# A change to a kernel

A Trainium2 kernel in raw Bass. Each change is traced through the code before it is run; then its result is given, and at the end why.

## The inputs

From the reference program:

~~~python
kernel_name = 'mk_gps_d1_gnn_r8_5b1157'
~~~

The reference program's inputs, by name, type and shape:

~~~text
x: float32 [1250, 768]
src: int32 [40000]
dst: int32 [40000]
edge_type_3: int32 [40000]
L0_gnn_W1: float32 [3, 768, 768]
L0_gnn_q1: float32 [768, 4]
L0_gnn_k1: float32 [768, 4]
L0_gnn_b1: float32 [768]
L0_gnn_W2: float32 [3, 768, 768]
L0_gnn_q2: float32 [768, 1]
L0_gnn_k2: float32 [768, 1]
L0_gnn_b2: float32 [768]
L0_mix_W_qkv: float32 [768, 2304]
L0_mix_b_qkv: float32 [2304]
L0_mix_W_out: float32 [768, 768]
L0_mix_b_out: float32 [768]
L0_ffn_weight_t: int8 [768, 768]
L0_ffn_bias: float32 [768]
~~~

## The kernel

This version passes the check below. Parts that the changes do not touch are left out, as marked.

~~~python
from contextlib import ExitStack
import concourse.bass as bass
from concourse import mybir
F32 = mybir.dt.float32
F16 = mybir.dt.float16
BF16 = mybir.dt.bfloat16
I32 = mybir.dt.int32
I8 = mybir.dt.int8
U16 = mybir.dt.uint16
ALU = mybir.AluOpType
ACT = mybir.ActivationFunctionType
AX = mybir.AxisListType
ds = bass.ds
P = 128
N = 1250
D = 768
E = 40000
R = 3
H = 4
HD = D // H
K6 = D // P
NB = -(-N // P)
NPAD = NB * P
TAIL = N - (NB - 1) * P
WD = 42
WK = WD * R
NW = -(-N // WD)
ND = NW * WD
DB = 3 * WD
NDB = ND // DB
DTAIL = N - (NDB - 1) * DB
ET = 125
NT = E // ET
NP = NT // 2
CW = 384
# ... lines 36 to 41 stand in the diff
BIG = -1e30
GW = 2 * DB
NG = ND // GW
M2_0 = 1
KEEP = 12800
WT_TILES = 2 * R * K6
PW = 25
OHS = 4
MAGIC = 12582912.0
def build(nc, x, src, dst, et, W1, q1, k1, b1, W2, q2, k2, b2, Wqkv, bqkv, Wo, bo, wf, bf, W1t, W2t, out):
    ctx = ExitStack()
    with ctx:
        def sem(name):
            return ctx.enter_context(nc.semaphore(name))
        base = 16512
        used = [base]
        def keep(name, shape, dt, size):
            n = size
            for s in shape[1:]:
                n *= s
            t = nc.alloc_sbuf_tensor_at(name, shape, dt, offset=used[0])
            used[0] += -(-n // 32) * 32
            return t
        def place(name, shape, dt, offset):
            return nc.alloc_sbuf_tensor_at(name, shape, dt, offset=base + KEEP + -(-offset // 32) * 32)
        ident = keep("ident", [P, P], F32, 4)
        ident16 = keep("ident16", [P, P], F16, 2)
        iota_s = keep("iota_s", [P, ND], F16, 2)
        iota_k = keep("iota_k", [P, WK], F16, 2)
        neg_w = keep("neg_w", [P, NW], F32, 4)
        kcol = keep("kcol", [P, NB, R * H], F32, 4)
        kcol_leak = keep("kcol_leak", [P, NB, R * H], F32, 4)
        mkt = keep("mkt", [P, H, NW], F32, 4)
        stat = keep("stat", [P, 2, 2, 6], F32, 4)
        mv = keep("mv", [P, 2, 2], F32, 4)
        rstd = keep("rstd", [P, 2, 1], F32, 4)
# ... lines 78 to 83 stand in the diff
        zm = keep("zm", [P, K6, 2 * K6], F32, 4)
        wqk_hi = keep("wqk_hi", [P, K6, 2 * R * H], F16, 2)
        wqk_lo = keep("wqk_lo", [P, K6, 2 * R * H], F16, 2)
        wqk2_hi = keep("wqk2_hi", [P, K6, 2 * R], F16, 2)
        wqk2_lo = keep("wqk2_lo", [P, K6, 2 * R], F16, 2)
        keyT = keep("keyT", [P, 2 * NT], F32, 4)
        srcT = keep("srcT", [P, 2 * NT], F32, 4)
        assert used[0] <= base + KEEP, used
        xt_hi = place("xt_hi", [P, K6, NPAD], F16, 0)
        xt_lo = place("xt_lo", [P, K6, NPAD], F16, 15360)
        wst = [place(f"wst{j}", [P, K6, CW], F32, 30720 + 9216 * j) for j in range(2)]
        w_hi = [place(f"w_hi{j}", [P, K6, CW], F16, 49152 + 4608 * j) for j in range(2)]
        w_lo = [place(f"w_lo{j}", [P, K6, CW], F16, 58368 + 4608 * j) for j in range(2)]
        X = place("X", [P, NB, D], F32, 67584)
        KF = place("KF", [P, NB, D], F32, 98304)
        V = place("V", [P, NB, K6, P + 1], F32, 129024)
        QF = place("QF", [P, K6, NPAD], F32, 159984)
        xn = [place(f"xn{j}", [P, D], F32, 159984 + 3072 * j) for j in range(2)]
        ev_t = [place(f"ev_t{j}", [P, CW], F32, 166400 + 1536 * j) for j in range(2)]
        ev_m = [place(f"ev_m{j}", [P, CW], F32, 169600 + 1536 * j) for j in range(2)]
        yt_hi = place("yt_hi", [P, K6, NPAD], F16, 98304)
        yt_lo = place("yt_lo", [P, K6, NPAD], F16, 98304 + 15360)
# ... lines 106 to 124 left out
        CT = place("CT", [P, NB, R, ND], U16, 124160)
# ... lines 126 to 159 left out
        he = place("he", [P, NDB, HD + 1], F32, 53760)
        he_z = place("he_z", [P, NDB, 1], F32, 123296)
        he_m = place("he_m", [P, NDB, HD], F32, 61536)
        he_e = place("he_e", [P, NDB, HD], F32, 115616)
        b1_bc = place("b1_bc", [P, D], F32, 69216)
        x2 = [place(f"x2_{r}", [P, NB, XR2], F16, (70784, 0, 30784)[r]) for r in range(R)]
        qb2 = [place(f"qb2_{j}", [P, 2, R, GW], F32, 101568 + 6048 * j) for j in range(2)]
        v2 = [place(f"v2_{j}", [P, GW], F32, 113664 + 1024 * j) for j in range(2)]
        p2 = [place(f"p2_{j}", [P, GW], F32, 115712 + 1024 * j) for j in range(2)]
        ph2 = [place(f"ph2_{j}", [P, GW + 4], F16, 117760 + 512 * j) for j in range(2)]
        pl2 = [place(f"pl2_{j}", [P, GW + 4], F16, 118784 + 512 * j) for j in range(2)]
        ot = [place(f"ot{j}", [P, D], F32, (67712, 119808)[j]) for j in range(2)]
        ac = [place(f"ac{j}", [P, D], F32, 61568 + 3072 * j) for j in range(2)]
        oz = [place(f"oz{j}", [P, 2], F32, 122880 + 32 * j) for j in range(2)]
# ... lines 174 to 178 left out
        al_2 = place("al_2", [32, R, 1, WD], F32, 117888)
        al2_2 = place("al2_2", [32, R, 1, WD], F32, 118400)
        mx_2 = place("mx_2", [32, 1, WD], F32, 118912)
# ... lines 182 to 195 stand in the diff
            return nc.dram_tensor(name, shape, dt, kind="Internal").ap()
        acc_d = scratch("acc_d", (NPAD, D), F32)
        xr_d = scratch("xr_d", (H, R, NB, P, 2 * HD), F16)
        x2_d = scratch("x2_d", (R, NB, P, 2 * D), F16)
# ... lines 200 to 202 left out
        tab_d = scratch("tab_d", (1, 4 * 32), I32)
        tq_d = scratch("tq_d", (2, R * H, ND), F32)
        tq2_d = scratch("tq2_d", (2, R, ND), F32)
        h_d = scratch("h_d", (ND, D), F32)
        y_d = scratch("y_d", (ND, D), F32)
        def sub(t, i):
            v = t[:, ds(i, 1)]
            if len(v.shape) == 2:
                return v
            names = "abcd"[:len(v.shape) - 2]
            return v.rearrange(f"p o {' '.join(names)} -> p (o {names[0]}) {' '.join(names[1:])}")
# ... lines 214 to 217 left out
        mv_done = sem("mv_done")
        vare_done = sem("vare_done")
        rstd_done = sem("rstd_done")
# ... lines 221 to 287 left out
        v_step = sem("v_step")
        x_done = sem("x_done")
        p_done = sem("p_done")
        phi_done = sem("phi_done")
        plo_done = sem("plo_done")
        mm_done = sem("mm_done")
# ... lines 294 to 307 left out
        q2b_in = [sem(f"q2b_in{j}") for j in range(2)]
        ac_in = [sem(f"ac_in{j}") for j in range(2)]
        o_step = sem("o_step")
# ... lines 311 to 324 stand in the diff
            out += [Wo[:, c * CW:(c + 1) * CW] for c in range(2)]
            out += [W1[r, :, c * CW:(c + 1) * CW] for r in range(R) for c in range(2)]
            return [w.rearrange("(k p) n -> p k n", p=P) for w in out]
# ... lines 328 to 373 left out
        def load_h(sp, hf):
            sp.dma_start(hn[hf][0:DB, :, :], h_d[:, hf * CW:(hf + 1) * CW].rearrange("(b p) n -> p b n", p=DB)).then_inc(hn_in[hf], 16)
        def store_x2(sp, m, i, j):
            r, hf = m // 2, m % 2
            sp.dma_start(x2_d[r, ds(i, 1), :, :].rearrange("o p (s n) -> p (o s) n", s=2)[:, :, hf * CW:(hf + 1) * CW],
                         ev2[j][:, :, :]).then_inc(ev_out[j], 16)
        def load_q2(sp, g):
            sp.dma_start(qb2[g % 2][:, :, :, :].rearrange("p s r d -> p (s r) d"),
                         tq2_d[:, :, g * GW:(g + 1) * GW].rearrange("s r d -> (s r) d").unsqueeze(0).to_broadcast([P, 2 * R, GW])
                         ).then_inc(q2b_in[g % 2], 16)
        def store_y(sp, g):
            for b in range(2):
                sp.wait_ge(o_step, 8 * g + 4 * b + 4)
# ... lines 387 to 394 stand in the diff
            for a, arr in enumerate((src, dst, et)):
                rows = arr.rearrange("(t e) -> t e", e=ET)
                sp.dma_start(e_int[:, 0:2, a, :], rows[0:2 * P, :].rearrange("(c p) e -> p c e", p=P)).then_inc(e_in, 16)
                sp.dma_start(e_int[0:NT - 2 * P, 2, a, :], rows[2 * P:NT, :]).then_inc(e_in, 16)
            sp.wait_ge(consts_done, 1)
            sp.dma_start(X[:, 0:NB - 1, :], x[0:(NB - 1) * P, :].rearrange("(b p) d -> p b d", p=P)).then_inc(x_in, 16)
            sp.dma_start(X[0:TAIL, NB - 1, :], x[(NB - 1) * P:N, :]).then_inc(x_in, 16)
            sp.dma_start(bk_bc[:, :], bqkv[D:3 * D].unsqueeze(0).to_broadcast([P, 2 * D])).then_inc(bias_in, 16)
            sp.dma_start(bq_col[:, :], bqkv[0:D].rearrange("(k p) -> p k", p=P), allow_slow_non_contiguous=True).then_inc(bias_in, 16)
            sp.dma_start(bsum[:, :], bo.unsqueeze(0).to_broadcast([P, D])).then_inc(bias_in, 16)
            sp.dma_start(b2_bc0[:, :], b2.unsqueeze(0).to_broadcast([P, D])).then_inc(bias_in, 16)
# ... lines 406 to 440 left out
            for r in range(R):
                rows = kq_d[R * H + r * H:R * H + (r + 1) * H, 0:ND]
# ... lines 443 to 514 left out
            for m in range(2 * R):
                if 2 <= m + 2 < 2 * R:
                    weights_load2(m + 2)
                if m == M2_0 + 3:
                    for j in range(2):
                        sp.wait_ge(ev_out[j], 16 * (R * NB + m * NB // 2) + 16)
                    sp.dma_start(x2[0][:, :, 0:2 * D], x2_d[0].rearrange("b p n -> p b n")).then_inc(x2_in[0], 16)
                with sp.Fori(0, NB // 2) as ii:
                    if M2_0 <= m < M2_0 + 3:
                        for jw in range(2):
                            w = 2 * (NB // 2 * (m - M2_0) + ii) + jw
                            sp.wait_ge(mk2_step, 2 * w + 1)
                            sp.dma_start(mb2[jw][0:WK, :], mb_d[ds(w, 1), :, :].rearrange("o p n -> (o p) n")).then_inc(mb_in[jw], 16)
# ... lines 528 to 539 left out
            for r in range(1, R):
                sp.dma_start(x2[r][:, :, 0:2 * D], x2_d[r].rearrange("b p n -> p b n")).then_inc(x2_in[r], 16)
            for g in range(NG):
                if g >= 2:
                    sp.wait_ge(v_step, V2_0 + 2 * (g - 1) * R * NB)
                    load_q2(sp, g)
                if g >= 1:
                    sp.wait_ge(o_step, 8 * g)
                for b in range(2):
# ... lines 549 to 568 stand in the diff
            pool.memset(ident[:, :], 0.0)
# ... lines 570 to 576 stand in the diff
                               pattern=[[-1, P]], channel_multiplier=1).then_inc(consts_done, 1)
            pool.wait_ge(consts_done, 3)
            pool.tensor_copy(ident16[:, :], ident[:, :]).then_inc(consts_done, 1)
            pool.iota(wlo[:, :], [[WK - 1, 2]], base=0, channel_multiplier=WK, allow_small_or_imprecise_dtypes=True)
            pool.iota(tix[:, 0, :].rearrange("p (t u) -> p t u", u=2), [[1, NP], [0, 2]], base=1, channel_multiplier=0, allow_small_or_imprecise_dtypes=True)
            pool.iota(tix[:, 1, :].rearrange("p (t u) -> p t u", u=2), [[1, NP], [0, 2]], base=1000, channel_multiplier=0, allow_small_or_imprecise_dtypes=True)
            pool.affine_select(out=ltri[:, :], in_=ones[0:32, 0:32], compare_op=ALU.is_gt, fill=0.0, base=0,
                               pattern=[[1, 32]], channel_multiplier=-1).then_inc(e_const, 1)
            def w_lo_part(c):
                pool.wait_ge(w_hi_done, c + 1)
# ... lines 587 to 600 stand in the diff
            w_lo_part(3)
            pool.iota(iota_s[:, :], [[1, ND]], base=0, channel_multiplier=0, allow_small_or_imprecise_dtypes=True)
            pool.iota(iota_k[:, :], [[1, WK]], base=0, channel_multiplier=0, allow_small_or_imprecise_dtypes=True)
            pool.iota(neg_w[:, :], [[-WK, NW]], base=0, channel_multiplier=0, allow_small_or_imprecise_dtypes=True).then_inc(consts_done, 1)
            pool.wait_ge(bias_in, 64)
            pool.tensor_tensor(bsum[:, :], bsum[:, :], b2_bc0[:, :], ALU.add).then_inc(xb_done, 1)
# ... lines 607 to 609 left out
            with pool.Fori(0, NB) as i:
                pool.tensor_tensor(sub(X, i), sub(X, i), bsum[:, :], ALU.add).then_inc(xb_done, 1)
# ... lines 612 to 614 left out
            for n in range(K6 * NRG):
                g, p6 = n // K6, n % K6
                pool.wait_ge(y_hi, n + 1)
                pool.tensor_tensor(yt_lo[:, p6, g * RG:(g + 1) * RG], yv[n % 2][:, :], yt_hi[:, p6, g * RG:(g + 1) * RG],
                                   ALU.subtract).then_inc(y_lo, 1)
# ... lines 620 to 622 left out
            pool.memset(CT[:, NB - 1, :, :], 0).then_inc(ct_clear, 1)
# ... lines 624 to 630 left out
            for h in range(H):
                for r in range(R):
                    with pool.Fori(0, NB // 2) as ss:
                        for j in range(2):
                            n = (h * R + r) * NB + 2 * ss + j
                            pool.wait_ge(phi_done, n + 1)
                            pool.wait_ge(mm_done, n + 1)
                            pool.tensor_tensor(pl[j][:, 0:ND], pf[j][:, :], ph[j][:, 0:ND], ALU.subtract).then_inc(plo_done, 1)
            pool.wait_ge(mm_done, H * R * NB + 2)
# ... lines 640 to 645 left out
            pool.memset(x2[0][:, :, 2 * D:2 * D + 1], 1.0)
            for j in range(2):
                pool.memset(ph2[j][:, GW:GW + 4], 0.0)
                pool.memset(pl2[j][:, GW:GW + 4], 0.0).then_inc(one_done, 1)
            pool.wait_ge(g_done, 18 * NB)
            for r in range(1, R):
                pool.memset(x2[r][:, :, 2 * D:2 * D + 1], 1.0).then_inc(one_done, 1)
            for g in range(NG):
                for r in range(R):
                    with pool.Fori(0, NB // 2) as ss:
                        for j in range(2):
                            n = H * R * NB + (g * R + r) * NB + 2 * ss + j
# ... lines 658 to 671 stand in the diff
                act.wait_ge(w_in[c % 2], 16 * (c // 2 + 1))
                if c >= 2:
                    weights_free(act, c - 2)
                act.activation(w_hi[c % 2][:, :, :], wst[c % 2][:, :, :], ACT.Copy).then_inc(w_hi_done, 1)
            w_hi_part(0)
            w_hi_part(1)
            with act.Fori(0, NB // 2) as ii:
                for j in range(2):
                    for hf in range(2):
                        n = 2 * (2 * ii + j) + hf
                        act.wait_ge(tr_done, n + 1)
                        act.activation(xt_hi[:, 3 * hf:3 * hf + 3, ds((2 * ii + j) * P, P)],
                                       ps[:, 2 * j + hf, 0:3 * P].rearrange("p (k n) -> p k n", k=3), ACT.Copy).then_inc(th_done, 1)
            for c in range(2):
                with act.Fori(0, NB // 2) as ii:
                    for j in range(2):
# ... lines 688 to 692 left out
                        act.activation(ev_m[j][:, :], ev_m[j][:, :], ACT.Exp, scale=-1.0).then_inc(kv_e, 1)
# ... lines 694 to 740 left out
            for p0, p1, chunk in w1_segments():
                with act.Fori(p0, p1) as wi:
                    for jw in range(2):
# ... lines 744 to 752 left out
                        for g in range(3):
# ... lines 754 to 757 left out
                            else:
                                rows = ND - (NB - 1) * P
# ... lines 760 to 812 left out
            def ht_hi(hf):
                with act.Fori(0, NDB // 2) as ii:
                    for j in range(2):
                        n = hf * NDB + 2 * ii + j
                        act.wait_ge(tr_done, 2 * NB + n + 1)
                        act.activation(xt_hi[:, 3 * hf:3 * hf + 3, ds((2 * ii + j) * DB, DB)],
                                       ps[:, j, 0:3 * DB].rearrange("p (k n) -> p k n", k=3), ACT.Copy).then_inc(th_done, 1)
# ... lines 820 to 823 left out
            for g in range(NRG):
                act.wait_ge(kr_done, NRG + g + 1)
                act.activation(kq2[:, g * RG:(g + 1) * RG], ps[0:2 * R, g, 0:RG], ACT.Copy).then_inc(kr_out, 1)
            act.wait_ge(kc_free, 2)
            act.activation(kcol_leak[:, :, 0:R], kcol[:, :, 0:R], ACT.Copy, scale=0.2).then_inc(kl_done, 1)
            w_hi_part(C_2 + 1)
            for m in range(2 * R):
                with act.Fori(0, NB // 2) as ii:
                    for j in range(2):
                        n = (2 * R + m) * NB + 2 * ii + j
                        act.wait_ge(ev_out[j], 16 * ((2 * R + m) * NB // 2 + ii) + 16)
                        act.wait_ge(g_done, 6 * NB + n + 1)
# ... lines 836 to 857 stand in the diff
            dve.sem_inc(g_free, 2)
            dve.sem_inc(q_free, 4)
            dve.sem_inc(y_lo, 2)
# ... lines 861 to 869 left out
            dve.scalar_tensor_tensor(e_key[:, 0:2, :], e_flt[:, 0:2, 1, :], 3.0, e_flt[:, 0:2, 2, :], ALU.mult, ALU.add)
            dve.scalar_tensor_tensor(e_key[0:rest, 2, :], e_flt[0:rest, 2, 1, :], 3.0, e_flt[0:rest, 2, 2, :], ALU.mult, ALU.add).then_inc(e_step, 1)
            dve.wait_ge(e_step, 2)
            for c, rows in enumerate((P, P, rest)):
                for m, op in enumerate((ALU.min, ALU.max)):
                    last = dve.tensor_reduce(tmm[0:rows, c, m:m + 1], e_key[0:rows, c, :], AX.X, op)
            last.then_inc(e_step, 1)
            dve.wait_ge(e_step, 3)
            dve.wait_ge(consts_done, 2)
            for c, rows in enumerate((P, P, rest)):
                for m in range(2):
                    last = dve.tensor_scalar(tbc[0:rows, c, m, :], ones[0:rows, 0:32], tmm[0:rows, c, m:m + 1], None, ALU.mult)
            last.then_inc(e_step, 1)
# ... lines 883 to 891 left out
            dve.scalar_tensor_tensor(ovl[:, :], srow[:, 1, :], wlo[:, 0:1], wrk[:, :], ALU.is_ge, ALU.mult).then_inc(e_row, 1)
            dve.wait_ge(e_row, 3)
            dve.scalar_tensor_tensor(srow[:, 0, :], ovl[:, :], -1000.0, tix[:, 1, :], ALU.mult, ALU.add)
            dve.tensor_tensor(srow[:, 1, :], ovl[:, :], tix[:, 0, :], ALU.mult).then_inc(e_row, 1)
            dve.wait_ge(e_row, 4)
            dve.tensor_reduce(tab[:, 3:4], srow[:, 0, :], AX.X, ALU.min)
            dve.tensor_reduce(tab[:, 4:5], srow[:, 1, :], AX.X, ALU.max).then_inc(e_row, 1)
# ... lines 899 to 901 left out
            dve.tensor_tensor(tab[:, 5:6], tab[:, 4:5], tab[:, 0:1], ALU.subtract).then_inc(e_base, 1)
            dve.wait_ge(e_base, 2)
            dve.tensor_scalar(tab[:, 1:2], tab[:, 5:6], 2.0, None, ALU.max).then_inc(e_row, 1)
            dve.wait_ge(e_tr, 2)
            dve.tensor_copy(tab[:, 2:3], ps[0:32, 4, 0:1]).then_inc(e_base, 1)
            dve.wait_ge(e_base, 3)
# ... lines 908 to 919 stand in the diff
                                  ps[:, 2 * j + hf, 0:3 * P].rearrange("p (k n) -> p k n", k=3),
# ... lines 921 to 927 stand in the diff
                    dve.wait_ge(tl_done, 2 * i + 2)
                    dve.tensor_scalar(xn[j][:, :], sub(X, i), mv[:, j, 0:1], rstd[:, j, :], ALU.subtract, ALU.mult).then_inc(ln_done, 1)
                for j in range(2):
# ... lines 931 to 934 left out
            for c in range(2):
                with dve.Fori(0, NB // 2) as ii:
                    for j in range(2):
# ... lines 938 to 940 left out
                        dve.tensor_tensor(ev_t[j][:, :], ps[:, 6 + j, 0:CW], bk_bc[:, c * CW:(c + 1) * CW], ALU.add).then_inc(g_free, 1)
                    for j in range(2):
                        n = c * NB + 2 * ii + j
                        dve.wait_ge(kv_e, n + 1)
                        dve.scalar_tensor_tensor(sub(KF, 2 * ii + j)[:, c * CW:(c + 1) * CW], ev_t[j][:, :], 0.0, ev_m[j][:, :],
                                                 ALU.max, ALU.add).then_inc(kv_out, 1)
            for c in range(2):
                with dve.Fori(0, NB // 2) as ii:
                    for j in range(2):
# ... lines 950 to 952 left out
                        dve.tensor_tensor(sub(V, i)[:, 3 * c:3 * c + 3, 0:P], ps[:, 6 + j, 0:CW].rearrange("p (k n) -> p k n", k=3),
                                          bk_bc[:, D + c * CW:D + (c + 1) * CW].rearrange("p (k n) -> p k n", k=3), ALU.add).then_inc(g_free, 1)
# ... lines 955 to 960 left out
            for p6 in range(K6):
                o = p6 % 3 * (P + 1)
                for hf in range(2):
                    h0, h1 = 64 * hf, 64 * hf + 64
                    dve.tensor_copy(kvd[h0:h1, p6, h0:h1], ps[h0:h1, 4 + p6 // 3, o + h0:o + h1])
                    last = dve.tensor_copy(zm[h0:h1, p6, 2 * p6 + hf:2 * p6 + hf + 1], ps[h0:h1, 4 + p6 // 3, o + P:o + P + 1])
# ... lines 967 to 1100 left out
            def head_z(h):
                if h == 0:
                    dve.wait_ge(b1_in, 16)
                for q, (b0, b_end) in enumerate(PARTS):
# ... lines 1105 to 1111 left out
                    for b in range(b0, b_end):
                        last = dve.scalar_tensor_tensor(he_m[0:DB, b, :], he[0:DB, b, 0:HD], he_z[0:DB, b, :], b1_bc[0:DB, h * HD:(h + 1) * HD],
# ... lines 1114 to 1158 left out
            dve.tensor_copy(kcol[:, :, 0:R], ps[:, 4, 0:NB * 2 * R].rearrange("p (i n) -> p i n", i=NB)[:, :, R:2 * R]).then_inc(kc_free, 1)
            dve.sem_inc(mk2_step, 4)
            for m in range(2 * R):
                if m == M2_0:
                    dve.wait_ge(k2_in, 48)
                with dve.Fori(0, NB // 2) as ii:
                    for j in range(2):
                        dve.wait_ge(xr_hi, (2 * R + m) * NB + 2 * ii + j + 1)
                        dve.tensor_tensor(ev2[j][:, 0, :], ps[:, 6 + j, 0:CW], ev2[j][:, 1, :], ALU.subtract).then_inc(g_free, 1)
                    if M2_0 <= m < M2_0 + 3:
                        for jw in range(2):
# ... lines 1170 to 1173 left out
                            dve.tensor_tensor_reduce(out=tt_junk2[jw][0:WK, :], in0=mb2[jw][0:WK, :], in1=kbc2[0:WK, :], scale=1.0, scalar=2 * BIG,
                                                     op0=ALU.add, op1=ALU.max, accum_out=mk2[jw][0:WK, :]).then_inc(mk2_step, 1)
                            dve.wait_ge(mk2_step, 2 * w + 5)
                            dve.tensor_copy(mkt[0:WK, 0, ds(w, 1)], mk2[jw][0:WK, :]).then_inc(mk2_step, 1)
                if m == 2 * R - 2:
                    softmax_tables(14, 1, 2, q2_in, 16, mr2, qr2, al_2, al2_2, mx_2, mx2_2, tq2)
            def group_out(g):
                dve.wait_ge(mm_done, H * R * NB + (g + 1) * R * NB + 2)
                for b in range(2):
# ... lines 1183 to 1243 stand in the diff
            pe.wait_ge(e_step, 4)
            for c, rows in enumerate((P, P, NT - 2 * P)):
                o = slice(c * P, c * P + rows)
                pe.transpose(ps[0:ET, 4, o], e_key[0:rows, c, :], ident[0:rows, 0:rows])
                pe.transpose(ps[0:ET, 5, o], e_flt[0:rows, c, 0, :], ident[0:rows, 0:rows])
                for m in range(2):
                    last = pe.transpose(ps[0:32, 6 + m, o], tbc[0:rows, c, m, :], ident[0:rows, 0:rows])
            last.then_inc(e_tr, 1)
# ... lines 1252 to 1254 left out
            with pe.Fori(0, NB // 2) as ii:
                for j in range(2):
                    i = 2 * ii + j
                    pe.wait_ge(ln_done, i + 1)
                    for hf in range(2):
                        pe.wait_ge(tl_done, 2 * i + hf + 1)
                        for k in range(3):
                            last = pe.transpose(ps[:, 2 * j + hf, k * P:(k + 1) * P], xn[j][:, (3 * hf + k) * P:(3 * hf + k + 1) * P], ident[:, :])
                        last.then_inc(tr_done, 1)
            def product(c, t_hi, t_lo, i, bank):
                hi, lo = w_hi[c % 2], w_lo[c % 2]
                for k in range(K6):
# ... lines 1267 to 1269 left out
                    last = pe.matmul(ps[:, bank, 0:CW], a_lo, hi[:, k, :], start=False, stop=(k == K6 - 1))
# ... lines 1271 to 1281 left out
            for p6 in range(K6):
                o = p6 % 3 * (P + 1)
                for b in range(NB):
                    rows = P if b < NB - 1 else TAIL
                    last = pe.matmul(ps[:, 4 + p6 // 3, o:o + P + 1], KF[0:rows, b, p6 * P:(p6 + 1) * P], V[0:rows, b, p6, :],
# ... lines 1287 to 1289 left out
            def wq_tile(t):
                r, nb = t // K6 % R, t % K6
                pe.wait_ge(wt_in[t % 3], 16 * (t // 3 + 1))
                for k in range(K6):
# ... lines 1294 to 1299 left out
                    last = pe.matmul(o, wt[t % 3][:, k * P:(k + 1) * P], q, start=(t % (WT_TILES // 2) == 0 and k == 0), stop=(nb == K6 - 1),
                                     skip_group_check=True)
                last.then_inc(wt_used, 1)
            for c in range(2):
                cc = C_Q + c
                pe.wait_ge(w_lo_done, cc + 1)
                for fb in range(3):
                    for k in range(K6):
                        w_h, w_l = w_hi[cc % 2][:, k, fb * P:(fb + 1) * P], w_lo[cc % 2][:, k, fb * P:(fb + 1) * P]
                        for step, (w, t) in enumerate(((w_h, xt_hi), (w_h, xt_lo), (w_l, xt_hi))):
                            for g in range(NRG):
# ... lines 1311 to 1313 left out
                                last = pe.matmul(ps[:, g, 0:RG], w, t[:, k, g * RG:(g + 1) * RG], start=(k == 0 and step == 0),
# ... lines 1315 to 1325 left out
            for g in range(NRG):
                for p6 in range(K6):
                    last = pe.matmul(ps[0:2 * K6, g, 0:RG], zm[:, p6, :], QF[:, p6, g * RG:(g + 1) * RG], start=(p6 == 0), stop=(p6 == K6 - 1))
# ... lines 1329 to 1341 left out
            def node_columns(hi, lo, n):
                for i in range(NB):
                    o = ps[:, 4, i * n:(i + 1) * n]
                    for k in range(K6):
# ... lines 1346 to 1348 left out
                        last = pe.matmul(o, a_lo, hi[:, k, :], start=False, stop=(k == K6 - 1), skip_group_check=True)
                last.then_inc(kc_done, 1)
            def node_rows(hi, lo, n):
                for g in range(NRG):
                    for k in range(K6):
                        for step, (w, t) in enumerate(((hi, xt_hi), (hi, xt_lo), (lo, xt_hi))):
                            last = pe.matmul(ps[0:n, g, 0:RG], w[:, k, :], t[:, k, g * RG:(g + 1) * RG], start=(k == 0 and step == 0),
# ... lines 1356 to 1370 left out
            def count_window(w, count, first):
                def tile(jj, start, stop):
                    pe.wait_ge(oh_rdy, first + jj + 1)
                    for u in range(2):
                        slot = (first + jj) % (OHS // 2) * 2 + u
                        for q in range(3):
                            last = pe.matmul(ps[:, q, 0:ND // 3], oh_k[0:ET, ds(slot, 1), :].rearrange("p o n -> p (o n)"),
# ... lines 1378 to 1385 left out
            for p0, p1, chunk in w1_segments():
# ... lines 1387 to 1389 left out
                with pe.Fori(p0, p1) as wi:
                    _, count, first = window(pe, 2 * wi, False)
                    for jw in range(2):
# ... lines 1393 to 1401 left out
                        for g in range(3):
                            pe.wait_ge(ct_done, 3 * w + g + 1)
                            for i in range(4 * g, min(4 * g + 4, NB)):
                                n = min(P, ND - i * P)
                                last = pe.transpose(ps[0:n, 3 + g, (i - 4 * g) * WK:(i - 4 * g + 1) * WK], c_row[0:WK, i * P:i * P + n], ident[0:WK, 0:WK])
# ... lines 1407 to 1415 left out
            for h in range(H):
                last = pe.transpose(ps[0:NW, 0, h * WK:(h + 1) * WK], mkt[0:WK, h, :], ident[0:WK, 0:WK])
# ... lines 1418 to 1420 left out
            def unit_products(n, h, r, s, j, first):
                rows = xrh[h % 2][:, r, :, :]
# ... lines 1423 to 1431 left out
                for b in range(NDB):
                    mm = pe.matmul(out[b], pl[j][:, b * DB:b * DB + P], hi, start=False, stop=False, skip_group_check=True)
# ... lines 1434 to 1445 left out
            for hf in range(2):
                pe.wait_ge(hn_in[hf], 16)
                for b in range(NDB):
                    pe.wait_ge(tl_done, 2 * NB + hf * NDB + b + 3)
                    for k in range(3):
                        last = pe.transpose(ps[:, b % 2, k * DB:(k + 1) * DB], hn[hf][0:DB, b, k * P:(k + 1) * P], ident[0:DB, 0:DB])
# ... lines 1452 to 1469 left out
            def unit_products2(g, r, s, j, first):
                rows = x2[r]
                def cols(a, b):
                    return rows[:, ds(s, 1), a:b].rearrange("p o n -> p (o n)")
                for b in range(2):
                    bank = 4 * (g % 2) + 2 * b
                    p_hi, p_lo = ph2[j][:, b * DB:b * DB + P], pl2[j][:, b * DB:b * DB + P]
                    for p, off, n1 in ((p_hi, D, 1), (p_hi, 0, 0), (p_lo, D, 1)):
                        start = first and p is p_hi and n1 == 1
                        pe.matmul(ps[:, bank, 0:CW], p, cols(off, off + CW), start=start, stop=False, skip_group_check=True)
                        mm = pe.matmul(ps[:, bank + 1, 0:CW + n1], p, cols(off + CW, off + D + n1), start=start, stop=False, skip_group_check=True)
                mm.then_inc(mm_done, 1)
            for g in range(NG):
                if g >= 2:
                    pe.wait_ge(o_step, 8 * (g - 1))
                if g == 1:
                    pe.wait_ge(g_free, 18 * NB + 2)
                for r in range(R):
# ... lines 1488 to 1492 left out
                    for s in range(2 if r == 0 else 0):
                        pe.wait_ge(plo_done, n0 + s + 3)
                        unit_products2(g, r, s, s, s == 0)
                    with pe.Fori(1 if r == 0 else 0, NB // 2) as ss:
                        for j in range(2):
# ... lines 1498 to 1504 stand in the diff
                if b >= 2:
# ... lines 1506 to 1520 stand in the diff
            ffn_product(NDB - 1)
_INS = ["x", "src", "dst", "edge_type_3", "L0_gnn_W1", "L0_gnn_q1", "L0_gnn_k1", "L0_gnn_b1", "L0_gnn_W2", "L0_gnn_q2",
        "L0_gnn_k2", "L0_gnn_b2", "L0_mix_W_qkv", "L0_mix_b_qkv", "L0_mix_W_out", "L0_mix_b_out", "L0_ffn_weight_t",
# ... lines 1524 to 1546 left out
~~~

## The check

Each version is built for the chip and then run in the instruction-level simulator with its race detector on. The run must end, and the outputs must be finite and agree with the reference within bounds. A version can fail by a data race, a semaphore race, a deadlock, NaN or inf, wrong values, a read of memory that it has not written, or a refusal by the build. The simulator fills memory that was never written with NaN and refuses most reads of bytes that still belong to an earlier tile.

## Change 1, to the kernel above

~~~diff
--- before.py
+++ after.py
@@ -36,6 +36,7 @@
 XH = 2 * HD + 2
 XR2 = 2 * D + 2
 V2_0 = 3 * H * R * NB // 2
+U2 = H * R * NB
 PARTS = ((0, 6), (6, NDB))
 NRG = 4
 RG = NPAD // NRG
@@ -78,6 +79,8 @@
         bq_col = keep("bq_col", [P, K6], F32, 4)
         cst = keep("cst", [P, 4], F32, 4)
         vare = keep("vare", [P, 2, 1], F32, 4)
+        fmv = keep("fmv", [P, NDB, 2], F32, 4)
+        frstd = keep("frstd", [P, NDB, 1], F32, 4)
         tick = keep("tick", [P, 2], F32, 4)
         ones = keep("ones", [P, P], F32, 4)
         tabrow = keep("tabrow", [1, 4 * 32], I32, 4)
@@ -182,14 +185,13 @@
         mx2_2 = place("mx2_2", [32, 1, WD], F32, 119104)
         tq2 = place("tq2", [32, 2, R, WD], F32, 119296)
         mk2 = [place(f"mk2_{j}", [P, 1], F32, 120320 + 32 * j) for j in range(2)]
-        wf8 = place("wf8", [P, K6, D // 4], I32, 0)
-        wf16 = place("wf16", [P, K6, D], F16, 4608)
-        bf_bc = place("bf_bc", [P, D], F32, 13824)
-        fx = [place(f"fx{j}", [P, D], F32, 16896 + 3072 * j) for j in range(2)]
-        fn = [place(f"fn{j}", [P, D], F32, 23040 + 3072 * j) for j in range(2)]
-        fq = [place(f"fq{j}", [P, D], F16, 29184 + 1536 * j) for j in range(2)]
-        fqt = [place(f"fqt{j}", [P, K6, P], F16, 32256 + 1536 * j) for j in range(2)]
-        fo = [place(f"fo{j}", [P, D], F32, 35328 + 3072 * j) for j in range(2)]
+        fx = place("fx", [P, NDB, D], F32, 70784)
+        wf16 = place("wf16", [P, K6, D], F16, 0)
+        bf_bc = place("bf_bc", [P, D], F32, 9216)
+        fn = [place(f"fn{j}", [P, D], F32, 12288 + 3072 * j) for j in range(2)]
+        fq = [place(f"fq{b}", [P, D], F16, 18432 + 1536 * b + 64 * (b >= NDB - 2)) for b in range(NDB)]
+        wf8 = place("wf8", [P, K6, D // 4], I32, 26112)
+        fqt = [place(f"fqt{j}", [P, K6, P], F16, 33856 + 1536 * j) for j in range(2)]
         ps = ctx.enter_context(nc.psum_tensor("ps", [P, 8, 512], F32))
         ps16 = ps[:, :, :].bitcast(F16)
         def scratch(name, shape, dt):
@@ -311,14 +313,15 @@
         ot_out = [sem(f"ot_out{j}") for j in range(2)]
         wf_in = sem("wf_in")
         wf_done = sem("wf_done")
-        fx_in = [sem(f"fx_in{j}") for j in range(2)]
+        fx_in = sem("fx_in")
         f_step = sem("f_step")
+        fq_done = sem("fq_done")
         f_tr = sem("f_tr")
         f_cp = sem("f_cp")
         f_mm = sem("f_mm")
+        fb_done = sem("fb_done")
         f_out = sem("f_out")
-        fo_done = sem("fo_done")
-        fo_st = [sem(f"fo_st{j}") for j in range(2)]
+        fo_st = sem("fo_st")
         def chunks():
             out = [Wqkv[:, D + c * CW:D + (c + 1) * CW] for c in range(4)]
             out += [Wqkv[:, c * CW:(c + 1) * CW] for c in range(2)]
@@ -387,8 +390,8 @@
                 sp.dma_start(y_d[(2 * g + b) * DB:(2 * g + b + 1) * DB, :], ot[b][0:DB, :]).then_inc(ot_out[b], 16)
         def store_out(sp, b):
             rows = DB if b < NDB - 1 else DTAIL
-            sp.wait_ge(fo_done, b + 1)
-            sp.dma_start(out[b * DB:b * DB + rows, :], fo[b % 2][0:rows, :]).then_inc(fo_st[b % 2], 16)
+            sp.wait_ge(f_out, 2 * b + 2)
+            sp.dma_start(out[b * DB:b * DB + rows, :], fx[0:rows, b, :]).then_inc(fo_st, 16)
         block = ctx.enter_context(nc.Block())
         @block.sync
         def _(sp):
@@ -549,20 +552,16 @@
                     sp.dma_start(ac[b][0:DB, :], acc_d[(2 * g + b) * DB:(2 * g + b + 1) * DB, :]).then_inc(ac_in[b], 16)
                 if g >= 1:
                     store_y(sp, g - 1)
-            store_y(sp, NG - 1)
             for b in range(2):
-                sp.wait_ge(ot_out[b], 16 * NG)
+                sp.wait_ge(ot_out[b], 16 * (NG - 1))
+            sp.wait_ge(mm_done, U2 + ((NG - 1) * R + 1) * NB + 2)
+            sp.dma_start(fx[0:DB, 0:NDB - 2, :], y_d.rearrange("(b p) n -> p b n", p=DB)[:, 0:NDB - 2, :]).then_inc(fx_in, 16)
+            sp.wait_ge(mm_done, U2 + ((NG - 1) * R + 2) * NB + 2)
             sp.dma_start(wf8[:, :, :], wf.rearrange("(k p) n -> p k n", p=P)).then_inc(wf_in, 16)
             sp.dma_start(bf_bc[:, :], bf.unsqueeze(0).to_broadcast([P, D])).then_inc(wf_in, 16)
             for b in range(NDB):
-                if b >= 2:
-                    sp.wait_ge(fo_done, b - 1)
-                sp.dma_start(fx[b % 2][0:DB, :], y_d[b * DB:(b + 1) * DB, :]).then_inc(fx_in[b % 2], 16)
-                if b >= 1:
-                    store_out(sp, b - 1)
-            store_out(sp, NDB - 1)
-            for j in range(2):
-                sp.wait_ge(fo_st[j], 16 * NDB // 2)
+                store_out(sp, b)
+            sp.wait_ge(fo_st, 16 * NDB)
         @block.gpsimd
         def _(pool):
             pool.memset(X[:, NB - 1, :], 0.0).then_inc(consts_done, 1)
@@ -570,7 +569,7 @@
             pool.memset(ones[:, :], 1.0)
             pool.memset(cst[:, 0:1], 1e-5)
             pool.memset(cst[:, 1:2], -0.5)
-            pool.memset(cst[:, 2:3], 0.02)
+            pool.memset(cst[:, 2:3], -MAGIC)
             pool.memset(V[:, :, :, P:P + 1].rearrange("p b k o -> p (b k) o"), 1.0).then_inc(consts_done, 1)
             pool.wait_ge(consts_done, 2)
             pool.affine_select(out=ident[:, :], in_=ident[:, :], compare_op=ALU.not_equal, fill=1.0, base=0,
@@ -587,14 +586,14 @@
                 if c >= 2:
                     weights_free(pool, c - 2)
                 pool.tensor_tensor(w_lo[c % 2][:, :, :], wst[c % 2][:, :, :], w_hi[c % 2][:, :, :], ALU.subtract).then_inc(w_lo_done, 1)
-            def rstd_part(j, n):
+            def rstd_part(j, n, mean_var, out):
                 pool.wait_ge(mv_done, n + 1)
-                pool.tensor_tensor(vare[:, j, :], mv[:, j, 1:2], cst[:, 0:1], ALU.add).then_inc(vare_done, 1)
+                pool.tensor_tensor(vare[:, j, :], mean_var[:, 1:2], cst[:, 0:1], ALU.add).then_inc(vare_done, 1)
                 pool.wait_ge(vare_done, n + 1)
-                pool.tensor_tensor(rstd[:, j, :], vare[:, j, :], cst[:, 1:2], ALU.pow).then_inc(rstd_done, 1)
+                pool.tensor_tensor(out, vare[:, j, :], cst[:, 1:2], ALU.pow).then_inc(rstd_done, 1)
             with pool.Fori(0, NB // 2) as ii:
                 for j in range(2):
-                    rstd_part(j, 2 * ii + j)
+                    rstd_part(j, 2 * ii + j, mv[:, j, :], rstd[:, j, :])
             w_lo_part(0)
             w_lo_part(1)
             w_lo_part(2)
@@ -658,14 +657,15 @@
                             pool.wait_ge(phi_done, n + 1)
                             pool.wait_ge(mm_done, n + 1)
                             pool.tensor_tensor(pl2[j][:, 0:GW], p2[j][:, :], ph2[j][:, 0:GW], ALU.subtract).then_inc(plo_done, 1)
-            def add_x(b):
-                pool.wait_ge(f_out, 2 * b + 2)
-                pool.tensor_tensor(fo[b % 2][0:DB, :], fo[b % 2][0:DB, :], fx[b % 2][0:DB, :], ALU.add).then_inc(fo_done, 1)
+                    if g == NG - 1 and r == 1:
+                        for b in range(NDB - 2):
+                            rstd_part(b % 2, NB + b, fmv[:, b, :], frstd[:, b, :])
+            for b in range(NDB - 2, NDB):
+                rstd_part(b % 2, NB + b, fmv[:, b, :], frstd[:, b, :])
+            pool.wait_ge(wf_in, 32)
             for b in range(NDB):
-                rstd_part(b % 2, NB + b)
-                if b >= 1:
-                    add_x(b - 1)
-            add_x(NDB - 1)
+                pool.wait_ge(f_step, 3 * b + 1)
+                pool.tensor_tensor(fx[0:DB, b, :], fx[0:DB, b, :], bf_bc[0:DB, :], ALU.add).then_inc(fb_done, 1)
         @block.scalar
         def _(act):
             def w_hi_part(c):
@@ -836,22 +836,41 @@
                         act.activation(ev2[j][:, 1, :], ps[:, 6 + j, 0:CW], ACT.Copy).then_inc(xr_hi, 1)
                 if m + 2 < 2 * R:
                     w_hi_part(C_2 + m + 2)
+            def exponentials2(g, r, ss):
+                n = U2 + (g * R + r) * NB + 2 * ss
+                for j in range(2):
+                    act.wait_ge(v_step, V2_0 + 2 * (n - U2 + j) + 2)
+                    act.activation(v2[j][:, :], v2[j][:, :], ACT.Exp).then_inc(x_done, 1)
+                for j in range(2):
+                    act.wait_ge(p_done, n + j + 3)
+                    act.wait_ge(mm_done, n + j + 1)
+                    act.activation(ph2[j][:, 0:GW], p2[j][:, :], ACT.Copy).then_inc(phi_done, 1)
+            def quantised(b):
+                act.wait_ge(f_step, 3 * b + 3)
+                act.activation(fq[b][0:DB, :], fn[b % 2][0:DB, :], ACT.Identity, bias=cst[0:DB, 2:3]).then_inc(fq_done, 1)
             for g in range(NG):
                 for r in range(R):
-                    with act.Fori(0, NB // 2) as ss:
-                        n = H * R * NB + (g * R + r) * NB + 2 * ss
-                        for j in range(2):
-                            act.wait_ge(v_step, V2_0 + 2 * (n - H * R * NB + j) + 2)
-                            act.activation(v2[j][:, :], v2[j][:, :], ACT.Exp).then_inc(x_done, 1)
-                        for j in range(2):
-                            act.wait_ge(p_done, n + j + 3)
-                            act.wait_ge(mm_done, n + j + 1)
-                            act.activation(ph2[j][:, 0:GW], p2[j][:, :], ACT.Copy).then_inc(phi_done, 1)
-            act.wait_ge(wf_in, 32)
-            act.activation(wf16[:, :, :], wf8[:, :, :].bitcast(I8), ACT.Copy).then_inc(wf_done, 1)
+                    if g < NG - 1 or r < 2:
+                        with act.Fori(0, NB // 2) as ss:
+                            exponentials2(g, r, ss)
+                    else:
+                        for ss in range(NB // 2):
+                            exponentials2(g, r, ss)
+                            if ss == 0:
+                                act.wait_ge(wf_in, 32)
+                                act.activation(wf16[:, :, :], wf8[:, :, :].bitcast(I8), ACT.Copy).then_inc(wf_done, 1)
+                                act.wait_ge(wf_done, 1)
+                            for b in range(2 * ss, min(2 * ss + 2, NDB - 2)):
+                                quantised(b)
+            def transposed(b):
+                act.wait_ge(f_tr, b + 1)
+                if b >= 2:
+                    act.wait_ge(f_mm, b - 1)
+                act.activation(fqt[b % 2][:, :, 0:DB], ps16[:, b % 2, 0:K6 * DB].rearrange("p (k n) -> p k n", k=K6), ACT.Copy).then_inc(f_cp, 1)
             for b in range(NDB):
-                act.wait_ge(f_tr, b + 1)
-                act.activation(fqt[b % 2][:, :, 0:DB], ps16[:, b % 2, 0:K6 * DB].rearrange("p (k n) -> p k n", k=K6), ACT.Copy).then_inc(f_cp, 1)
+                transposed(b)
+                if b == 2 or b == 4:
+                    quantised(NDB - 2 + (b - 2) // 2)
         @block.vector
         def _(dve):
             dve.sem_inc(tl_done, 4)
@@ -908,12 +927,12 @@
             dve.wait_ge(e_row, 6)
             dve.tensor_copy(tabi[:, :], tab[:, 0:4]).then_inc(e_row, 1)
             dve.wait_ge(x_in, 32)
-            def row_stats(src, j, n, rows=P):
+            def row_stats(src, j, n, mean_var, rows=P):
                 for hf in range(2):
                     dve.bn_stats(stat[0:rows, j, hf, :], src[0:rows, hf * CW:(hf + 1) * CW]).then_inc(st_done, 1)
                 dve.wait_ge(st_done, 2 * n + 2)
                 dve.memset(tick[:, j:j + 1], 0.0)
-                dve.bn_aggr(mv[0:rows, j, :], stat[0:rows, j, :, :].rearrange("p a b -> p (a b)")).then_inc(mv_done, 1)
+                dve.bn_aggr(mean_var[0:rows, :], stat[0:rows, j, :, :].rearrange("p a b -> p (a b)")).then_inc(mv_done, 1)
             def lo_half(i, j, hf):
                 dve.wait_ge(th_done, 2 * i + hf + 1)
                 dve.tensor_tensor(xt_lo[:, 3 * hf:3 * hf + 3, ds(i * P, P)],
@@ -921,7 +940,7 @@
                                   xt_hi[:, 3 * hf:3 * hf + 3, ds(i * P, P)], ALU.subtract).then_inc(tl_done, 1)
             with dve.Fori(0, NB // 2) as ii:
                 for j in range(2):
-                    row_stats(sub(X, 2 * ii + j), j, 2 * ii + j)
+                    row_stats(sub(X, 2 * ii + j), j, 2 * ii + j, mv[:, j, :])
                 for j in range(2):
                     i = 2 * ii + j
                     dve.wait_ge(rstd_done, i + 1)
@@ -1183,61 +1202,78 @@
                     k = 8 * g + 4 * b
                     bank = 4 * (g % 2) + 2 * b
                     dve.wait_ge(ac_in[b], 16 * (g + 1))
-                    if g >= 1:
+                    if 1 <= g < NG - 1:
                         dve.wait_ge(ot_out[b], 16 * g)
+                    y = ot[b] if g < NG - 1 else fx[:, NDB - 2 + b, :]
                     dve.tensor_scalar(oz[b][0:DB, 0:1], ps[0:DB, bank + 1, CW:CW + 1], 1e-30, None, ALU.max).then_inc(o_step, 1)
                     dve.wait_ge(o_step, k + 1)
                     dve.reciprocal(oz[b][0:DB, 1:2], oz[b][0:DB, 0:1]).then_inc(o_step, 1)
                     dve.wait_ge(o_step, k + 2)
                     for hf in range(2):
-                        dve.scalar_tensor_tensor(ot[b][0:DB, hf * CW:(hf + 1) * CW], ps[0:DB, bank + hf, 0:CW], oz[b][0:DB, 1:2],
+                        dve.scalar_tensor_tensor(y[0:DB, hf * CW:(hf + 1) * CW], ps[0:DB, bank + hf, 0:CW], oz[b][0:DB, 1:2],
                                                  ac[b][0:DB, hf * CW:(hf + 1) * CW], ALU.mult, ALU.add).then_inc(o_step, 1)
+            def weights_part(g, r, ss):
+                n = U2 + (g * R + r) * NB + 2 * ss
+                for j in range(2):
+                    s = 2 * ss + j
+                    dve.wait_ge(p_done, n + j + 1)
+                    dve.tensor_scalar(v2[j][:, :], qb2[g % 2][:, 1, r, :], sub(kcol_leak, s)[:, r:r + 1], None, ALU.add).then_inc(v_step, 1)
+                    dve.wait_ge(v_step, V2_0 + 2 * (n - U2 + j) + 1)
+                    dve.scalar_tensor_tensor(v2[j][:, :], qb2[g % 2][:, 0, r, :], sub(kcol, s)[:, r:r + 1], v2[j][:, :],
+                                             ALU.add, ALU.max).then_inc(v_step, 1)
+                for j in range(2):
+                    dve.wait_ge(x_done, n + j + 1)
+                    dve.wait_ge(plo_done, n + j + 1)
+                    dve.scalar_tensor_tensor(p2[j][:, :], v2[j][:, :], 2.0,
+                                             CT[:, ds(2 * ss + j, 1), r, g * GW:(g + 1) * GW].rearrange("p o n -> p (o n)"),
+                                             ALU.min, ALU.mult).then_inc(p_done, 1)
+            def quantise(b):
+                j = b % 2
+                dve.wait_ge(rstd_done, NB + b + 1)
+                if b >= 2:
+                    dve.wait_ge(fq_done, b - 1)
+                dve.tensor_scalar(fn[j][0:DB, :], fx[0:DB, b, :], fmv[0:DB, b, 0:1], frstd[0:DB, b, :], ALU.subtract, ALU.mult).then_inc(f_step, 1)
+                dve.wait_ge(f_step, 3 * b + 1)
+                dve.tensor_scalar(fn[j][0:DB, :], fn[j][0:DB, :], 50.0, MAGIC, ALU.mult, ALU.add).then_inc(f_step, 1)
+                dve.wait_ge(f_step, 3 * b + 2)
+                dve.tensor_scalar(fn[j][0:DB, :], fn[j][0:DB, :], MAGIC + 127.0, MAGIC - 128.0, ALU.min, ALU.max).then_inc(f_step, 1)
             for g in range(NG):
                 dve.wait_ge(q2b_in[g % 2], 16 * (g // 2 + 1))
                 for r in range(R):
-                    with dve.Fori(0, NB // 2) as ss:
-                        n = H * R * NB + (g * R + r) * NB + 2 * ss
-                        for j in range(2):
-                            s = 2 * ss + j
-                            dve.wait_ge(p_done, n + j + 1)
-                            dve.tensor_scalar(v2[j][:, :], qb2[g % 2][:, 1, r, :], sub(kcol_leak, s)[:, r:r + 1], None, ALU.add).then_inc(v_step, 1)
-                            dve.wait_ge(v_step, V2_0 + 2 * (n - H * R * NB + j) + 1)
-                            dve.scalar_tensor_tensor(v2[j][:, :], qb2[g % 2][:, 0, r, :], sub(kcol, s)[:, r:r + 1], v2[j][:, :],
-                                                     ALU.add, ALU.max).then_inc(v_step, 1)
-                        for j in range(2):
-                            dve.wait_ge(x_done, n + j + 1)
-                            dve.wait_ge(plo_done, n + j + 1)
-                            dve.scalar_tensor_tensor(p2[j][:, :], v2[j][:, :], 2.0,
-                                                     CT[:, ds(2 * ss + j, 1), r, g * GW:(g + 1) * GW].rearrange("p o n -> p (o n)"),
-                                                     ALU.min, ALU.mult).then_inc(p_done, 1)
+                    if g < NG - 1 or r == 0:
+                        with dve.Fori(0, NB // 2) as ss:
+                            weights_part(g, r, ss)
+                    else:
+                        for ss in range(NB // 2):
+                            weights_part(g, r, ss)
+                            for b in range(2 * ss, min(2 * ss + 2, NDB - 2)):
+                                if r == 1:
+                                    if b == 0:
+                                        dve.wait_ge(fx_in, 16)
+                                    row_stats(fx[:, b, :], b % 2, NB + b, fmv[:, b, :], DB)
+                                else:
+                                    if b == 0:
+                                        dve.wait_ge(mm_done, U2 + ((NG - 1) * R + 2) * NB + 2)
+                                    quantise(b)
                     if r == 0 and g >= 1:
                         group_out(g - 1)
             group_out(NG - 1)
+            dve.wait_ge(o_step, 8 * NG)
+            for b in range(NDB - 2, NDB):
+                row_stats(fx[:, b, :], b % 2, NB + b, fmv[:, b, :], DB)
             def block_out(b):
-                j = b % 2
+                dve.wait_ge(fb_done, b + 1)
                 dve.wait_ge(f_mm, b + 1)
-                if b >= 2:
-                    dve.wait_ge(fo_st[j], 16 * (b // 2))
                 for hf in range(2):
-                    dve.scalar_tensor_tensor(fo[j][0:DB, hf * CW:(hf + 1) * CW], ps[0:DB, 2 + 2 * j + hf, 0:CW], 0.02 * 0.01,
-                                             bf_bc[0:DB, hf * CW:(hf + 1) * CW], ALU.mult, ALU.add).then_inc(f_out, 1)
-            for b in range(NDB):
-                j = b % 2
-                dve.wait_ge(fx_in[j], 16 * (b // 2 + 1))
-                row_stats(fx[j][:, :], j, NB + b, DB)
-                dve.wait_ge(rstd_done, NB + b + 1)
-                if b >= 2:
-                    dve.wait_ge(f_tr, b - 1)
-                dve.tensor_scalar(fn[j][0:DB, :], fx[j][0:DB, :], mv[0:DB, j, 0:1], rstd[0:DB, j, :], ALU.subtract, ALU.mult).then_inc(f_step, 1)
-                dve.wait_ge(f_step, 4 * b + 1)
-                dve.tensor_scalar(fn[j][0:DB, :], fn[j][0:DB, :], 50.0, MAGIC, ALU.mult, ALU.add).then_inc(f_step, 1)
-                dve.wait_ge(f_step, 4 * b + 2)
-                dve.tensor_scalar(fn[j][0:DB, :], fn[j][0:DB, :], -MAGIC, 127.0, ALU.add, ALU.min).then_inc(f_step, 1)
-                dve.wait_ge(f_step, 4 * b + 3)
-                dve.tensor_scalar(fq[j][0:DB, :], fn[j][0:DB, :], -128.0, None, ALU.max).then_inc(f_step, 1)
-                if b >= 1:
-                    block_out(b - 1)
-            block_out(NDB - 1)
+                    cols = slice(hf * CW, (hf + 1) * CW)
+                    dve.scalar_tensor_tensor(fx[0:DB, b, cols], ps[0:DB, 4 + 2 * (b % 2) + hf, 0:CW], 0.02 * 0.01, fx[0:DB, b, cols],
+                                             ALU.mult, ALU.add).then_inc(f_out, 1)
+            block_out(0)
+            quantise(NDB - 2)
+            block_out(1)
+            quantise(NDB - 1)
+            for b in range(2, NDB):
+                block_out(b)
         @block.tensor
         def _(pe):
             pe.wait_ge(consts_done, 4)
@@ -1498,7 +1534,7 @@
                             pe.wait_ge(plo_done, n0 + 2 * ss + j + 3)
                             unit_products2(g, r, 2 * ss + j, j, False)
             pe.wait_ge(wf_done, 1)
-            pe.wait_ge(o_step, 8 * NG)
+            pe.wait_ge(o_step, 8 * NG - 8)
             def ffn_product(b):
                 j = b % 2
                 pe.wait_ge(f_cp, b + 1)
@@ -1506,15 +1542,16 @@
                     pe.wait_ge(f_out, 2 * (b - 1))
                 for hf in range(2):
                     for k in range(K6):
-                        mm = pe.matmul(ps[0:DB, 2 + 2 * j + hf, 0:CW], fqt[j][:, k, 0:DB], wf16[:, k, hf * CW:(hf + 1) * CW],
+                        mm = pe.matmul(ps[0:DB, 4 + 2 * j + hf, 0:CW], fqt[j][:, k, 0:DB], wf16[:, k, hf * CW:(hf + 1) * CW],
                                        start=(k == 0), stop=(k == K6 - 1))
                 mm.then_inc(f_mm, 1)
+            pe.wait_ge(o_step, 8 * NG)
             for b in range(NDB):
-                pe.wait_ge(f_step, 4 * b + 4)
+                pe.wait_ge(fq_done, b + 1)
                 if b >= 2:
                     pe.wait_ge(f_cp, b - 1)
                 for k in range(K6):
-                    last = pe.transpose(ps16[:, b % 2, k * DB:(k + 1) * DB], fq[b % 2][0:DB, k * P:(k + 1) * P], ident16[0:DB, 0:DB])
+                    last = pe.transpose(ps16[:, b % 2, k * DB:(k + 1) * DB], fq[b][0:DB, k * P:(k + 1) * P], ident16[0:DB, 0:DB])
                 last.then_inc(f_tr, 1)
                 if b >= 1:
                     ffn_product(b - 1)
~~~

### Trace

1. The hunks, in order.
 - `U2` names the unit offset H·R·NB = 120.
 - `fmv` and `frstd` join the keep area.
 - The FFN buffers move: `fx` becomes ten blocks at 70784; `wf16`, `bf_bc`, `fn`, `fq[0..9]`, `wf8`, `fqt` lie from 0 to 36928; `fo` goes.
 - Semaphores: `fx_in` and `fo_st` become single; `fq_done` and `fb_done` are new; `fo_done` goes.
 - SP: output is stored from `fx`, and blocks 0..7 are loaded by one DMA after unit r=0 of g=4.
 - Pool: `cst[:,2:3]` becomes -MAGIC, `rstd_part` takes `mean_var, out`, and the bias is added into `fx`.
 - ACT: `quantised` and `transposed` are added and the last r loop is unrolled.
 - DVE: `row_stats` takes `mean_var`, `quantise` is interleaved, and `group_out(4)` writes `fx`.
 - : FFN products use banks 4..7, and the transposes read `fq[b]`.

2. Does the keep area still fit? In bytes, padded to 32: ident 512, ident16 256, iota_s 2528, iota_k 256, neg_w 128 give 3680. kcol, kcol_leak, mkt at 480 each give 5120. stat 96, mv 32, rstd 32, bq_col 32, cst 32, vare 32 give 5376. fmv 96 and frstd 64 give 5536. tick 32, ones 512, tabrow 512 give 6592. zm 288, wqk 2·288, wqk2 2·96 give 7648. keyT and srcT at 2560 each give 12768. The limit is 12800, so the assert holds.

3. Do the moved buffers overlap live data? x2[0] is 70784..101544, x2[1] 0..30760, x2[2] 30784..61544. `fx` is 10·3072 = 30720 bytes, ending at 101504, inside x2[0]. fq7 ends at 30720; fq8 starts at 18432+12288+64 = 30784, in x2[2]; `fqt` ends at 36928. `wf8` at 26112..30720 shares bytes with fq5..fq7.
 - `fx`: SP waits `mm_done` at U2+13·10+2, past the last read of x2[0] (the units carry an offset of 2).
 - x2[1]: the `wf8` load waits for U2+14·10+2, and DVE waits for the same value before `quantise(0)` writes `fn`.
 - fq5: ACT waits `wf_done` 1 before any `quantised`, so the cast has finished reading `wf8`.
 - fq8: it needs f_step 27, which follows `group_out(4)` and thus all matmuls.
 Each one closes.

4. Is `y_d` complete when SP loads it? The stores of g=0..3 give 64 on each `ot_out`, and SP waits `16 * (NG - 1)` = 64. Only blocks 0..7 are read. Blocks 8 and 9 are written by `group_out(4)` into `fx[:, 8/9, :]`, and `dve.wait_ge(o_step, 8 * NG)` precedes their statistics. This closes.

5. Who writes the new `fmv` and `frstd` before their first read? The writer is `dve.bn_aggr(mean_var[0:rows, :], ...)`, called as `row_stats(fx[:, b, :], b % 2, NB + b, fmv[:, b, :], DB)`. There rows = DB = 126, so partitions 0..125 of `fmv[:, b, :]` are written.
 The reader is `pool.tensor_tensor(vare[:, j, :], mean_var[:, 1:2], cst[:, 0:1], ALU.add)`, with mean_var = `fmv[:, b, :]` and no row bound, so it reads partitions 0..127.
 Does anything fill partitions 126 and 127? `fmv` is a new keep tensor with its own bytes, below every `place` offset, and no line in the diff memsets it. The lines left out are untouched by the change, so they cannot name it.
 Before the change the same instruction read `mv[:, j, 1:2]`, whose 128 rows the first layer norm had filled with rows=P. That cover is gone.
 For b=0 Pool waits `mv_done` 11, then reads two partitions that hold the simulator's NaN fill. If that read were let through, the sum and the `pow` would carry that NaN into `vare` and `frstd` rows 126 and 127. Later readers stop at 0:DB, so no output row depends on it, yet the read itself is of unwritten memory, and it recurs for every b.

6. Do the interleaved waits deadlock? At g=4, r=1, ss=0 DVE waits `fx_in` 16; PE needs only r=0 units, all issued, and `group_out(3)` came before. At r=2 DVE waits for r=1 matmuls, whose weights are already produced. `quantise(0)` needs `rstd_done` 11, which Pool gives after its r=1 loop. ACT's `quantised(0)` needs f_step 3, given by DVE after its ss=0 part. None waits on itself.

7. The tail: PE transposes b=0,1, then runs `ffn_product(0)`; `block_out(0)` follows and lets `quantise(8)` run with fq_done 7 already reached. ACT runs `transposed(2)` (f_tr 3, f_mm 1), then `quantised(8)`. `transposed(4)` needs f_mm 3; product 2 needs f_out 2, so it is available. `quantised(9)` needs f_step 30 after `block_out(1)`, and product 1 has no dependence on it. Products 4..9 follow `block_out(2)` onward. The order ends cleanly.

8. PSUM and the residual: g=4 uses banks 0..3, and the products use banks 4..7, which were freed at o_step 32; transposes into banks 0 and 1 wait for 40. Pool adds the bias into `fx[b]` after f_step 3b+1, when the normalising read has completed, and `block_out` waits `fb_done` b+1. SP stores after f_out 2b+2. No unordered pair appears. Pool touches SBUF only, as the Trainium skill's PSUM page requires.

9. Does the quantising arithmetic hold? The clamp now works on MAGIC-shifted values between MAGIC-128 and MAGIC+127, all exact in fp32, and ACT subtracts through a -MAGIC bias into fp16. The Trainium skill's ScalarE page gives the affine as one rounded fused multiply-add, so integers come out intact.

10. Weighing: step 5 is met on every schedule, at the first `rstd_part` with b=0 in g=4, r=1, ahead of any final output. No earlier fault was found. The forecast is a refusal for reading partitions 126 and 127 of `fmv`, never written; it might be reported as NaN on the way instead.

Verdict before the run: it reads memory that it has not written, or goes out of bounds (chance of passing: 8 in 100).

### Result

The version read memory that it had not written, or went out of bounds.

~~~text
RuntimeError: Attempt to read data for sbuf tensor fmv_63 (id: 20) accessed memory that's partially uninitialized
~~~

## Trying a fix

Step 5 already found this fault: `fmv_63` in the message is the tensor `fmv`, whose partitions 126 and 127 the Pool add reads unwritten. The repair tried limits both `rstd_part` instructions to the `DB` rows that the statistics fill, while the first layer norm keeps all `P` rows.

~~~diff
--- before.py
+++ after.py
@@ -587,9 +587,9 @@
                     weights_free(pool, c - 2)
                 pool.tensor_tensor(w_lo[c % 2][:, :, :], wst[c % 2][:, :, :], w_hi[c % 2][:, :, :], ALU.subtract).then_inc(w_lo_done, 1)
-            def rstd_part(j, n, mean_var, out):
+            def rstd_part(j, n, mean_var, out, rows=P):
                 pool.wait_ge(mv_done, n + 1)
-                pool.tensor_tensor(vare[:, j, :], mean_var[:, 1:2], cst[:, 0:1], ALU.add).then_inc(vare_done, 1)
+                pool.tensor_tensor(vare[0:rows, j, :], mean_var[0:rows, 1:2], cst[0:rows, 0:1], ALU.add).then_inc(vare_done, 1)
                 pool.wait_ge(vare_done, n + 1)
-                pool.tensor_tensor(out, vare[:, j, :], cst[:, 1:2], ALU.pow).then_inc(rstd_done, 1)
+                pool.tensor_tensor(out[0:rows, :], vare[0:rows, j, :], cst[0:rows, 1:2], ALU.pow).then_inc(rstd_done, 1)
             with pool.Fori(0, NB // 2) as ii:
                 for j in range(2):
@@ -660,7 +660,7 @@
                     if g == NG - 1 and r == 1:
                         for b in range(NDB - 2):
-                            rstd_part(b % 2, NB + b, fmv[:, b, :], frstd[:, b, :])
+                            rstd_part(b % 2, NB + b, fmv[:, b, :], frstd[:, b, :], DB)
             for b in range(NDB - 2, NDB):
-                rstd_part(b % 2, NB + b, fmv[:, b, :], frstd[:, b, :])
+                rstd_part(b % 2, NB + b, fmv[:, b, :], frstd[:, b, :], DB)
             pool.wait_ge(wf_in, 32)
             for b in range(NDB):
~~~

With `rows=DB`, the Pool reads exactly the 126 partitions that `bn_aggr` wrote, and `quantise` reads only those of `frstd`. The default `rows=P` leaves the first norm's accesses alone. No space or count changes. The risk is a fault that the early stop hid, in the interleaved waits, the reused `stat` and `vare` slots or a left-out reader of the changed `cst` column; the traced orders make a pass the likelier outcome. Chance of passing: 80 in 100.

The patched version passed the check.

The pass confirms that the row bound ends the refused read and that the bounded version finishes with results in bounds; the patched version was not run on a chip. The patch cures the fault: the Pool no longer touches rows that `bn_aggr` left unwritten. It adds no wait and gives up no overlap or part of the change. Filling `fmv` once beforehand would be another place to mend. The five changed lines ran only together.

## Why change 1 failed

The deciding rule, that a read of unwritten memory is refused, comes from the check's statement.

By the code, only the checker objects: the add and the `pow` work per partition, and rows 126 and 127 reach no result, since `quantise` reads `0:DB` of both tensors. The failing version was not run on a chip.

The trace in hindsight. The trace's forecast was right, and step 5 decided it. The result settles step 10's open alternative: the refusal came rather than a reported NaN. Recurrence of the read for later b was not shown, since the run stopped at the refusal.

The patched version's pass agrees with the try's forecast that a pass was the likelier outcome.

To carry over. When statistics move from a buffer that an earlier full-height pass had filled to a fresh tensor, compare the partitions its writer covers with those of every reader, helper functions without a row bound included.
